# Batch-norm statistics moved into the prep stage, and the product-key Vector pipeline run two tiles ahead

A Trainium2 kernel in raw Bass, reviewed for correctness before it was run.

## The reference

~~~python
import numpy as np
import jax
import jax.numpy as jnp
def _softmax(x, axis=-1):
    return jax.nn.softmax(x, axis=axis)
def _gelu(x):
    return jax.nn.gelu(x, approximate=True)
def _silu(x):
    return jax.nn.silu(x)
def _sigmoid(x):
    return jax.nn.sigmoid(x)
def _layernorm(x, axis=-1, eps=1e-05):
    m = jnp.mean(x, axis=axis, keepdims=True)
    v = jnp.var(x, axis=axis, keepdims=True)
    return (x - m) / jnp.sqrt(v + eps)
def _scatter_add(tgt, idx, src, axis=0):
    return tgt.at[idx].add(src)
def _segment_sum(src, seg, n):
    return jax.ops.segment_sum(src, seg, n)
kernel_name = 'mk_macaron_d2_jaxref_r8_503637'
def setup_inputs(seed: int=0):
    np.random.seed(seed)
    _w = jnp.asarray
    def _L0_attn_setup():
        import jax, jax.numpy as jnp
        import numpy as np
        NUM_HEADS = 16
        D_MODEL = 128
        HEAD_DIM = D_MODEL // NUM_HEADS
        WINDOW = 64
        SCALE = 8.0 / HEAD_DIM
        LN_EPS = 1e-05
        def _layernorm(t, gamma, beta):
            mu = jnp.mean(t, axis=-1, keepdims=True)
            var = jnp.var(t, axis=-1, keepdims=True)
            return (t - mu) * jax.lax.rsqrt(var + LN_EPS) * gamma + beta
        key = jax.random.key(seed)
        ks = jax.random.split(key, 4)
        x = jax.random.normal(ks[0], (4, 1024, D_MODEL), dtype=jnp.float32)
        W_qkv = jax.random.normal(ks[1], (D_MODEL, 3 * D_MODEL), dtype=jnp.float32) * D_MODEL ** (-0.5)
        ln_gamma = jnp.ones((HEAD_DIM,), dtype=jnp.float32)
        ln_beta = jnp.zeros((HEAD_DIM,), dtype=jnp.float32)
        W_proj = jax.random.normal(ks[2], (D_MODEL, D_MODEL), dtype=jnp.float32) * D_MODEL ** (-0.5)
        b_proj = jax.random.normal(ks[3], (D_MODEL,), dtype=jnp.float32) * 0.02
        return {'x': x, 'W_qkv': W_qkv, 'ln_gamma': ln_gamma, 'ln_beta': ln_beta, 'W_proj': W_proj, 'b_proj': b_proj}
    _L0_attn_in = _L0_attn_setup()
    def _L0_ffn_setup():
        import jax, jax.numpy as jnp
        import numpy as np
        D_MODEL = 128
        M = 64
        INNER = 16
        key = jax.random.key(seed)
        ks = jax.random.split(key, 9)
        def init(k, shape, fan_in):
            bound = 1.0 / np.sqrt(fan_in)
            return jax.random.uniform(k, shape, jnp.float32, -bound, bound)
        x = jax.random.normal(ks[0], (16, 512, D_MODEL), dtype=jnp.float32)
        Win = init(ks[1], (D_MODEL, M), D_MODEL)
        bin_ = init(ks[2], (M,), D_MODEL)
        W1 = init(ks[3], (M, INNER), 1)
        b1 = init(ks[4], (M, INNER), 1)
        W2 = init(ks[5], (M, INNER), INNER)
        b2 = init(ks[6], (M,), INNER)
        Wout = init(ks[7], (M, D_MODEL), M)
        bout = init(ks[8], (D_MODEL,), M)
        return {'x': x, 'Win': Win, 'bin_': bin_, 'W1': W1, 'b1': b1, 'W2': W2, 'b2': b2, 'Wout': Wout, 'bout': bout}
    _L0_ffn_in = _L0_ffn_setup()
    def _L1_attn_setup():
        import jax, jax.numpy as jnp
        import numpy as np
        D_MODEL = 128
        N_HEADS = 16
        TOP_FACTOR = 5
        key = jax.random.key(seed)
        ks = jax.random.split(key, 9)
        B, L, D = (2, 512, D_MODEL)
        s = 0.02
        return {'x': jax.random.normal(ks[0], (B, L, D), dtype=jnp.float32), 'Wq': jax.random.normal(ks[1], (D, D), dtype=jnp.float32) * s, 'bq': jnp.zeros((D,), dtype=jnp.float32), 'Wk': jax.random.normal(ks[2], (D, D), dtype=jnp.float32) * s, 'bk': jnp.zeros((D,), dtype=jnp.float32), 'Wv': jax.random.normal(ks[3], (D, D), dtype=jnp.float32) * s, 'bv': jnp.zeros((D,), dtype=jnp.float32), 'Wo': jax.random.normal(ks[4], (D, D), dtype=jnp.float32) * s, 'bo': jnp.zeros((D,), dtype=jnp.float32)}
    _L1_attn_in = _L1_attn_setup()
    def _L1_ffn_setup():
        import jax, jax.numpy as jnp
        import numpy as np
        TOPK = 8
        BN_EPS = 1e-05
        key = jax.random.key(seed)
        ks = jax.random.split(key, 5)
        b, n, d = (2, 128, 128)
        h, nk, kd = (8, 32, 128)
        ne = nk * nk
        scale = 0.02
        return {'inputs': jax.random.normal(ks[0], (b, n, d), jnp.float32), 'gamma': jnp.ones((d,), jnp.float32), 'beta': jnp.zeros((d,), jnp.float32), 'w_q': jax.random.normal(ks[1], (2 * h * kd, d), jnp.float32) * scale, 'keys': jax.random.normal(ks[2], (h, nk, 2, kd), jnp.float32) * scale, 'key_in': jax.random.normal(ks[3], (ne, d), jnp.float32) * scale, 'key_out': jax.random.normal(ks[4], (ne, d), jnp.float32) * scale}
    _L1_ffn_in = _L1_ffn_setup()
    _d = {'L0_attn_x': _L0_attn_in['x'], 'L0_attn_W_qkv': _L0_attn_in['W_qkv'], 'L0_attn_ln_gamma': _L0_attn_in['ln_gamma'], 'L0_attn_ln_beta': _L0_attn_in['ln_beta'], 'L0_attn_W_proj': _L0_attn_in['W_proj'], 'L0_attn_b_proj': _L0_attn_in['b_proj'], 'L0_ffn_Win': _L0_ffn_in['Win'], 'L0_ffn_bin_': _L0_ffn_in['bin_'], 'L0_ffn_W1': _L0_ffn_in['W1'], 'L0_ffn_b1': _L0_ffn_in['b1'], 'L0_ffn_W2': _L0_ffn_in['W2'], 'L0_ffn_b2': _L0_ffn_in['b2'], 'L0_ffn_Wout': _L0_ffn_in['Wout'], 'L0_ffn_bout': _L0_ffn_in['bout'], 'L1_attn_Wq': _L1_attn_in['Wq'], 'L1_attn_bq': _L1_attn_in['bq'], 'L1_attn_Wk': _L1_attn_in['Wk'], 'L1_attn_bk': _L1_attn_in['bk'], 'L1_attn_Wv': _L1_attn_in['Wv'], 'L1_attn_bv': _L1_attn_in['bv'], 'L1_attn_Wo': _L1_attn_in['Wo'], 'L1_attn_bo': _L1_attn_in['bo'], 'L1_ffn_gamma': _L1_ffn_in['gamma'], 'L1_ffn_beta': _L1_ffn_in['beta'], 'L1_ffn_w_q': _L1_ffn_in['w_q'], 'L1_ffn_keys': _L1_ffn_in['keys'], 'L1_ffn_key_in': _L1_ffn_in['key_in'], 'L1_ffn_key_out': _L1_ffn_in['key_out']}
    _x0 = _d['L0_attn_x']
    _d['L0_attn_x'] = jax.random.normal(jax.random.fold_in(jax.random.key(seed), 1), (16, 256, 128), dtype=_x0.dtype)
    del _x0
    return _d
def reference(L0_attn_x, L0_attn_W_qkv, L0_attn_ln_gamma, L0_attn_ln_beta, L0_attn_W_proj, L0_attn_b_proj, L0_ffn_Win, L0_ffn_bin_, L0_ffn_W1, L0_ffn_b1, L0_ffn_W2, L0_ffn_b2, L0_ffn_Wout, L0_ffn_bout, L1_attn_Wq, L1_attn_bq, L1_attn_Wk, L1_attn_bk, L1_attn_Wv, L1_attn_bv, L1_attn_Wo, L1_attn_bo, L1_ffn_gamma, L1_ffn_beta, L1_ffn_w_q, L1_ffn_keys, L1_ffn_key_in, L1_ffn_key_out):
    def _L0_attn_ref(x, W_qkv, ln_gamma, ln_beta, W_proj, b_proj):
        import jax, jax.numpy as jnp
        import numpy as np
        NUM_HEADS = 16
        D_MODEL = 128
        HEAD_DIM = D_MODEL // NUM_HEADS
        WINDOW = 64
        SCALE = 8.0 / HEAD_DIM
        LN_EPS = 1e-05
        def _layernorm(t, gamma, beta):
            mu = jnp.mean(t, axis=-1, keepdims=True)
            var = jnp.var(t, axis=-1, keepdims=True)
            return (t - mu) * jax.lax.rsqrt(var + LN_EPS) * gamma + beta
        B, N, C = x.shape
        nw = N // WINDOW
        xw = x.reshape(B * nw, WINDOW, C)
        qkv = (xw @ W_qkv).reshape(B * nw, WINDOW, 3, NUM_HEADS, HEAD_DIM)
        q, k, v = (qkv[:, :, 0], qkv[:, :, 1], qkv[:, :, 2])
        q = _layernorm(q, ln_gamma, ln_beta)
        k = _layernorm(k, ln_gamma, ln_beta)
        attn = jnp.einsum('bqhd,bkhd->bhqk', q * SCALE, k)
        attn = jax.nn.softmax(attn, axis=-1)
        out = jnp.einsum('bhqk,bkhd->bqhd', attn, v).reshape(B * nw, WINDOW, C)
        out = out @ W_proj + b_proj
        return out.reshape(B, N, C)
    def _L0_ffn_ref(x, Win, bin_, W1, b1, W2, b2, Wout, bout):
        import jax, jax.numpy as jnp
        import numpy as np
        D_MODEL = 128
        M = 64
        INNER = 16
        s = jnp.einsum('btd,dm->btm', x, Win) + bin_
        h = jax.nn.relu(s[..., None] * W1 + b1)
        g = jnp.einsum('btmh,mh->btm', h, W2) + b2
        out = jnp.einsum('btm,md->btd', g, Wout) + bout
        return out
    def _L1_attn_ref(x, Wq, bq, Wk, bk, Wv, bv, Wo, bo):
        import jax, jax.numpy as jnp
        import numpy as np
        D_MODEL = 128
        N_HEADS = 16
        TOP_FACTOR = 5
        B, L, D = x.shape
        H = N_HEADS
        hd = D // H
        BH = B * H
        top_u = max(1, L // TOP_FACTOR)
        def proj(W, b):
            y = x @ W.T + b
            return y.reshape(B, L, H, hd).transpose(0, 2, 1, 3).reshape(BH, L, hd)
        Q = proj(Wq, bq)
        K = proj(Wk, bk)
        V = proj(Wv, bv)
        query_norms = jnp.linalg.norm(Q, axis=2)
        _, top_idx = jax.lax.top_k(query_norms, top_u)
        Q_sel = jnp.take_along_axis(Q, top_idx[:, :, None], axis=1)
        scale = 1.0 / hd ** 0.5
        scores = jnp.einsum('bud,bld->bul', Q_sel, K) * scale
        attn = jax.nn.softmax(scores, axis=-1)
        out_sel = jnp.einsum('bul,bld->bud', attn, V)
        out_full = jnp.zeros((BH, L, hd), dtype=x.dtype)
        out_full = out_full.at[jnp.arange(BH)[:, None], top_idx].set(out_sel)
        out = out_full.reshape(B, H, L, hd).transpose(0, 2, 1, 3).reshape(B, L, D)
        return out @ Wo.T + bo
    def _L1_ffn_ref(inputs, gamma, beta, w_q, keys, key_in, key_out):
        import jax, jax.numpy as jnp
        import numpy as np
        TOPK = 8
        BN_EPS = 1e-05
        b, n, d = inputs.shape
        h, nk, _, kd = keys.shape
        k = TOPK
        x = inputs.reshape(b * n, d)
        mu = jnp.mean(x, axis=0)
        var = jnp.mean(jnp.square(x - mu), axis=0)
        xn = (x - mu) * jax.lax.rsqrt(var + BN_EPS) * gamma + beta
        q = (xn @ w_q.T).reshape(b, n, 2, h, kd).transpose(2, 0, 1, 3, 4)
        sim = jnp.einsum('pbnhd,hkpd->pbnhk', q, keys)
        s, i = jax.lax.top_k(sim, k)
        sx, sy = (s[0], s[1])
        ix, iy = (i[0], i[1])
        all_scores = (sx[..., :, None] + sy[..., None, :]).reshape(b, n, h, k * k)
        all_idx = (ix[..., :, None] * nk + iy[..., None, :]).reshape(b, n, h, k * k)
        scores, pk = jax.lax.top_k(all_scores, k)
        idx = jnp.take_along_axis(all_idx, pk, axis=-1)
        w_down = key_in[idx]
        w_up = key_out[idx]
        o = jnp.einsum('bnd,bnhkd->bnhk', inputs, w_down)
        o = jax.nn.gelu(o, approximate=False) * jax.nn.softmax(scores, axis=-1)
        return jnp.einsum('bnhk,bnhkd->bnd', o, w_up)
    x = L0_attn_x
    x = x + 0.5 * _L0_ffn_ref(_layernorm(x, axis=-1), L0_ffn_Win, L0_ffn_bin_, L0_ffn_W1, L0_ffn_b1, L0_ffn_W2, L0_ffn_b2, L0_ffn_Wout, L0_ffn_bout)
    x = x + _L0_attn_ref(_layernorm(x, axis=-1), L0_attn_W_qkv, L0_attn_ln_gamma, L0_attn_ln_beta, L0_attn_W_proj, L0_attn_b_proj)
    x = x + 0.5 * _L0_ffn_ref(_layernorm(x, axis=-1), L0_ffn_Win, L0_ffn_bin_, L0_ffn_W1, L0_ffn_b1, L0_ffn_W2, L0_ffn_b2, L0_ffn_Wout, L0_ffn_bout)
    x = x + 0.5 * _L1_ffn_ref(_layernorm(x, axis=-1), L1_ffn_gamma, L1_ffn_beta, L1_ffn_w_q, L1_ffn_keys, L1_ffn_key_in, L1_ffn_key_out)
    x = x + _L1_attn_ref(_layernorm(x, axis=-1), L1_attn_Wq, L1_attn_bq, L1_attn_Wk, L1_attn_bk, L1_attn_Wv, L1_attn_bv, L1_attn_Wo, L1_attn_bo)
    x = x + 0.5 * _L1_ffn_ref(_layernorm(x, axis=-1), L1_ffn_gamma, L1_ffn_beta, L1_ffn_w_q, L1_ffn_keys, L1_ffn_key_in, L1_ffn_key_out)
    return x
_drawn_inputs = setup_inputs
def setup_inputs(seed=0):
    import zlib
    import numpy as np
    out = dict(_drawn_inputs(seed))
    spreads = {'L0_attn_ln_gamma': (1.0, 0.2),
     'L0_attn_ln_beta': (0.0, 0.1),
     'L1_attn_bq': (0.0, 0.8),
     'L1_attn_bk': (0.0, 0.8),
     'L1_attn_bv': (0.0, 0.8),
     'L1_attn_bo': (0.0, 0.1),
     'L1_ffn_gamma': (1.0, 0.6),
     'L1_ffn_beta': (0.0, 0.8)}
    factors = {'L0_attn_b_proj': 3.181,
     'L0_ffn_bin_': 8.0,
     'L1_attn_Wq': 6.629,
     'L1_attn_Wk': 8.0,
     'L1_attn_Wv': 8.0,
     'L1_attn_Wo': 5.731,
     'L1_ffn_w_q': 8.0,
     'L1_ffn_keys': 8.0,
     'L1_ffn_key_in': 8.0,
     'L1_ffn_key_out': 8.0}
    for name, (base, spread) in spreads.items():
        noise = np.random.default_rng([zlib.crc32(name.encode()), seed]).standard_normal(out[name].shape)
        drawn = base * np.exp(spread * noise) if base else spread * noise
        out[name] = jnp.asarray(drawn.astype(out[name].dtype))
    for name, factor in factors.items():
        out[name] = (out[name] * factor).astype(out[name].dtype)
    return out
~~~

## The kernel before

This version passed the check below.

Parts that the change does not touch are left out, as marked.

~~~python
import concourse.bass as bass
from concourse import mybir
from contextlib import ExitStack
import numpy as np
P = 128
D = 128
BATCH, SEQ = 16, 256
T = BATCH * SEQ
NT = T // P
HEADS, HD = 16, 8
WIN = 64
GT = 4
NG = NT // GT
GW = GT * P
NP_ = NT // 2
M_FF, INNER = 64, 16
NJ = INNER // 2
TOP_U = SEQ // 5
PH, NK, KD, TOPK = 8, 32, 128, 8
NE = NK * NK
NCH = NE // P
LN_EPS = 1e-5
STAGES = 6
JPE = 3
SLOTS = 64
PAIRS = HEADS // 2
def build(nc, A, out):
    fp32 = mybir.dt.float32
    ALU = mybir.AluOpType
    ACT = mybir.ActivationFunctionType
    X = mybir.AxisListType.X
    ctx = ExitStack()
    with ctx:
        def sb(name, shape):
            return ctx.enter_context(nc.sbuf_tensor(name, shape, fp32))
        def sem(name):
            return ctx.enter_context(nc.semaphore(name))
# ... lines 38 to 103 left out
        bank = [ctx.enter_context(nc.psum_tensor(f"bank{i}", [P, 512], fp32)) for i in range(8)]
# ... lines 105 to 168 left out
        OSTEP = 48
# ... lines 170 to 174 left out
        NPAIR = NT // 2
# ... lines 176 to 204 left out
        FAR = 1e15
        SPREAD = 60.0
        def keyed(par, q):
            return bank[par][:, q * 256:(q + 1) * 256].rearrange("p (h k) -> p k h", h=PH)
        def twice(kh):
            return kh.unsqueeze(3).to_broadcast([P, NK, PH, 2])
        def best2(par, q):
            return top8[:, par, q * PH:(q + 1) * PH, 0:2].unsqueeze(1).to_broadcast([P, NK, PH, 2])
        def rowblock(par, b):
            return rows5[:, par, b, :].rearrange("p (k h r) -> p k h r", h=PH, r=2)
        keysn, o = cut(20000, 4, P)
# ... lines 216 to 219 left out
        NWF, NW = 14, 28
        SET_W2O = 3 + JPE
        SET_FFN = SET_W2O + 2
        SET_W1T = SET_FFN + 3
        SET_KEYS = SET_W1T + 1
        SET_ALL = SET_KEYS + 3
        @block.sync
        def _(sp):
# ... lines 228 to 232 left out
            for g in range(NG):
                sp.dma_start(x_sb[:, g * GT:(g + 1) * GT, :], xv[:, g * GT:(g + 1) * GT, :]).then_inc(s_x, 16)
            sp.dma_start(ident[:, :], A["c_ident"]).then_inc(s_id, 16)
            for r in range(2):
# ... lines 237 to 269 left out
            for n in range(2 * NT):
                sp.wait_ge(pk["T"], 2 * n + 1)
                for c in range(4):
                    r = slice(c * NK, (c + 1) * NK)
# ... lines 274 to 276 left out
            for g in range(4):
                sp.dma_start(ov[:, g * 8:(g + 1) * 8, :], x_sb[:, g * 8:(g + 1) * 8, :]).then_inc(s_out, 16)
            sp.wait_ge(s_out, 64)
        @block.gpsimd
        def _(pool):
# ... lines 282 to 286 left out
            def head_keys_0(s):
# ... lines 288 to 298 left out
                def for_qk(u, par):
                    if not inside(u):
                        return
                    if not (isinstance(u, int) and u < 2):
                        pool.wait_ge(s["qk"], u - 1)
                    nc.gpsimd.tensor_copy(xq0[:, par, :], xT[:, bass.ds(u * SEQ, SEQ)]).then_inc(s["xq"], 1)
                def for_v(u, par):
                    if not inside(u):
                        return
                    if not (isinstance(u, int) and u < 2):
                        pool.wait_ge(s["v"], u - 1)
                    nc.gpsimd.tensor_copy(xv0[:, par, :], xT[:, bass.ds(u * SEQ, SEQ)]).then_inc(s["xv"], 1)
                def sequence(u, par):
                    masked(u + 2, par)
# ... lines 313 to 323 left out
            def values(s):
                nc.gpsimd.tensor_copy(xs1, xT[:, 0:SEQ]).then_inc(s["xs"], 1)
                with pool.Fori(1, NP_) as b:
                    pool.wait_ge(s["qv"], b)
                    nc.gpsimd.tensor_copy(xs1, xT[:, bass.ds(b * SEQ, SEQ)]).then_inc(s["xs"], 1)
            def product_keys(s, f):
                pool.wait_ge(s["bsc"], 2 * f + 2)
                def normed(n, par):
# ... lines 332 to 334 left out
                    if not (f == 0 and isinstance(n, int) and n < 1):
                        pool.wait_ge(s["zt"], base + n)
                    nc.gpsimd.tensor_copy(xs5, xT[:, bass.ds(n * P, P)]).then_inc(s["xs"], 1)
                    pool.wait_ge(s["xs"], base + n + 1)
                    pool.sem_inc(s_go, 1)
# ... lines 340 to 355 left out
                def threshold(n, par):
# ... lines 357 to 364 left out
                    nc.gpsimd.tensor_tensor(both, both, wmask, ALU.mult).then_inc(s["W"], 1)
                def tile(n, par, gpar, ahead=True):
                    threshold(n, par)
                    if not (isinstance(n, int) and n < 2):
# ... lines 369 to 375 left out
                with pool.Fori(1, NPAIR // 2 - 1) as q:
                    for c in range(4):
                        tile(4 * q + c, c % 2, 1 - c // 2)
                for n in range(NT - 4, NT):
                    tile(n, n % 2, 1 - n // 2 % 2, ahead=False)
                combine(NT - 2, 0, 1)
                combine(NT - 1, 1, 1)
            nc.gpsimd.memset(rowsD[:, :, :, :], 0.0).then_inc(pk["dz"], 1)
            pool.sem_inc(pk["cg"], 2)
            for k in range(STAGES):
                s = pr
                pool.wait_ge(s["tr"], 2 + (k + 1) * NG)
                if k == 0 or k == 2:
                    pool.wait_ge(s_set, SET_FFN)
                    add_row(ffn_add, ff["cb"])
                if k == 1:
                    pool.wait_ge(s_w, 16 * NW)
                    add_row(bproj_bc, L0["cb"])
                    pool.wait_ge(s["ev"], 2 + (k + 1) * NG)
                    head_keys_0(L0)
                if k == 4:
                    add_row(bo_bc, L1["cb"])
                    pool.wait_ge(s["ev"], 2 + (k + 1) * NG)
                    values(L1)
                if k == 3 or k == 5:
                    pool.wait_ge(pr["ev"], 2 + (k + 1) * NG)
                    product_keys(pk, (k - 3) // 2)
        @block.vector
        def _(dve):
            dve.sem_inc(pk["x"], 1)
            dve.sem_inc(ff["x"], 2)
            dve.sem_inc(L0["sub"], 4)
            dve.sem_inc(L1["x"], 1)
            def setup_ffn():
# ... lines 410 to 412 left out
                nc.vector.tensor_tensor(b1e[:, :], b1e[:, :], b1c[:, :], ALU.add).then_inc(s_set, 1)
                nc.vector.tensor_copy(b2r[:, :], b2c[:, 0:1].to_broadcast([M_FF, P])).then_inc(s_set, 1)
                for j in range(JPE):
                    nc.vector.tensor_scalar(w2o[:, j, :], wout2[:, :], w2c[:, j:j + 1], None,
# ... lines 417 to 421 left out
            def setup_rest():
# ... lines 423 to 433 left out
                nc.vector.scalar_tensor_tensor(wqk[:, :].rearrange("p (h d) -> p h d", d=HD),
                                               wmean[:, :].unsqueeze(2).to_broadcast([P, 2 * HEADS, HD]), -1.0 / HD, w,
                                               ALU.mult, ALU.add).then_inc(L0["wc"], 1)
                dve.wait_ge(L0["hm"], 3)
# ... lines 438 to 441 left out
                nc.vector.tensor_copy(keysT, bank[2][:, :]).then_inc(s_set, 1)
                for half in range(2):
                    nc.vector.tensor_copy(kinT[:, :, :, 16 * half:16 * (half + 1)].rearrange("p j c i -> p i c j"),
                                          bank[3 + half][:, :].rearrange("p (i c j) -> p i c j", c=4, j=NCH)).then_inc(s_set, 1)
                dve.wait_ge(s_ps, 3)
                nc.vector.tensor_copy(weff[:, :], bank[5][:, :]).then_inc(s_set, 1)
                dve.wait_ge(s_set, SET_ALL)
            def statistics(first, count, s, updated):
                dve.wait_ge(s["x"], updated)
                dve.sem_inc(s_go, 1)
                for t in range(count):
                    nc.vector.bn_stats(stats[:, bass.ds(first + t, 1), :],
                                       x_sb[:, bass.ds(first + t, 1), :]).then_inc(pr["stat"], 1)
            def prep(k):
                s, base = pr, k * NG
                if k == 0:
                    dve.wait_ge(s_x, 16 * NG)
                    with dve.Fori(0, NT) as n:
                        nc.vector.bn_stats(stats[:, bass.ds(n, 1), :], x_sb[:, bass.ds(n, 1), :]).then_inc(s["stat"], 1)
                dve.wait_ge(s["stat"], (k + 1) * NT)
                even, odd = stats[:, :, 1], stats[:, :, 4]
                nc.vector.tensor_tensor(negmean[:, :], even, odd, ALU.add).then_inc(s["aggr"], 1)
                nc.vector.tensor_tensor(mdiff[:, :], even, odd, ALU.subtract).then_inc(s["aggr"], 1)
                nc.vector.tensor_tensor(vareps[:, :], stats[:, :, 2], stats[:, :, 5], ALU.add).then_inc(s["aggr"], 1)
                dve.wait_ge(s["aggr"], 3 * (k + 1))
                nc.vector.tensor_scalar(negmean[:, :], negmean[:, :], -0.5, None, ALU.mult).then_inc(s["nm"], 1)
                nc.vector.scalar_tensor_tensor(mdiff[:, :], mdiff[:, :], 0.25, mdiff[:, :], ALU.mult,
                                               ALU.mult).then_inc(s["sq"], 1)
                nc.vector.tensor_scalar(vareps[:, :], vareps[:, :], 1.0 / D, LN_EPS, ALU.mult,
                                        ALU.add).then_inc(s["sq"], 1)
                dve.wait_ge(s["sq"], 2 * (k + 1))
                nc.vector.tensor_tensor(vareps[:, :], vareps[:, :], mdiff[:, :], ALU.add).then_inc(s["ve"], 1)
                dve.wait_ge(s["sd"], k + 1)
                nc.vector.reciprocal(rstd[:, :], stdev[:, :]).then_inc(s["rstd"], 1)
                dve.wait_ge(s["rstd"], k + 1)
                dve.wait_ge(s["nm"], k + 1)
                def normalise(n, par):
                    dve.wait_ge(s["tr"], base + n + 1)
                    for t in range(GT):
                        c = n * GT + t
                        last = nc.vector.tensor_scalar(xn[:, par, t, :], x_sb[:, bass.ds(c, 1), :],
                                                       negmean[:, bass.ds(c, 1)], rstd[:, bass.ds(c, 1)],
                                                       ALU.add, ALU.mult)
                    last.then_inc(s["xn"], 1)
                with dve.Fori(0, NG // 2) as i:
                    for par in range(2):
                        normalise(2 * i + par, par)
            def ffn(s, f):
                base = f * NG
                def sums(g, par):
                    if not (isinstance(g, int) and g < 2 and f == 0):
                        dve.wait_ge(s["o"], base + g + 1)
                    for i in range(NJ - JPE):
                        j = JPE + i
                        dve.wait_ge(s["h"], NJ * (base + g) + i + 1)
                        if i == 0:
                            nc.vector.tensor_scalar(hsum[:, par, :], h_ff[:, par, j, :], w2c[:, j:j + 1], None,
                                                    ALU.mult).then_inc(s["hs"], 1)
                        else:
                            dve.wait_ge(s["hs"], (NJ - JPE) * (base + g) + i)
                            nc.vector.scalar_tensor_tensor(hsum[:, par, :], h_ff[:, par, j, :], w2c[:, j:j + 1],
                                                           hsum[:, par, :], ALU.mult, ALU.add).then_inc(s["hs"], 1)
                def update(g, par):
                    dve.wait_ge(s["o"], base + g + 3)
                    dve.wait_ge(s["cb"], base + g + 1)
                    xg = x_sb[:, bass.ds(g * GT, GT), :].rearrange("p a b -> p (a b)")
                    nc.vector.scalar_tensor_tensor(xg, bank[4 + par][:, :], 0.5, xg, ALU.mult,
                                                   ALU.add).then_inc(s["x"], 1)
                    statistics(g * GT, GT, s, base + g + 3)
                sums(0, 0)
                with dve.Fori(0, NG // 2 - 1) as i:
                    sums(2 * i + 1, 1)
                    update(2 * i, 0)
                    sums(2 * i + 2, 0)
                    update(2 * i + 1, 1)
                sums(NG - 1, 1)
                update(NG - 2, 0)
                update(NG - 1, 1)
            def l0(s):
                def inside(u):
                    return not isinstance(u, int) or 0 <= u < NP_
                def spread(u):
                    if not inside(u):
# ... lines 525 to 528 left out
                def scale(u):
                    if not inside(u):
                        return
                    dve.wait_ge(s["y0"], u + 1)
                    nc.vector.tensor_tensor(step0, root0, root0, ALU.mult).then_inc(s["nt"], 1)
                    dve.wait_ge(s["nt"], 2 * u + 1)
                    nc.vector.scalar_tensor_tensor(step0, var0, LN_EPS, step0, ALU.add, ALU.mult).then_inc(s["nt"], 1)
                    dve.wait_ge(s["nt"], 2 * u + 2)
                    nc.vector.scalar_tensor_tensor(rs0, step0, -3.0, root0, ALU.add, ALU.mult).then_inc(s["rs"], 1)
                    dve.wait_ge(s["rs"], u + 1)
                    nc.vector.tensor_tensor(qn0.rearrange("p a (h d) -> p (a h) d", d=HD),
                                            bank[4][:, :].rearrange("p (h d) -> p h d", d=HD),
                                            rs0.unsqueeze(2).to_broadcast([P, 64, HD]), ALU.mult).then_inc(s["qn"], 1)
                def values(u, par):
                    if not inside(u):
# ... lines 544 to 558 left out
                def less_max(u, t):
                    if not inside(u):
                        return
                    for hh in range(2):
                        at = 4 * u + 2 * t + hh
                        sv = bank[2 * t + hh][:, :].rearrange("p (h k) -> p h k", k=WIN)
                        dve.wait_ge(s["mx"], at + 1)
                        if not (isinstance(u, int) and u == 0):
                            dve.wait_ge(s["pt"], at - 3)
                        nc.vector.tensor_tensor(E0[:, t, hh, :].rearrange("p (h k) -> p h k", k=WIN), sv,
                                                mx0[:, 2 * t + hh, :].unsqueeze(2).to_broadcast([P, 8, WIN]),
                                                ALU.subtract).then_inc(s["sub"], 1)
                def normalise(u):
                    if not inside(u):
                        return
# ... lines 574 to 577 left out
                    for t in range(2):
                        last = nc.vector.tensor_tensor(on0[:, t, :].rearrange("p (h d) -> p h d", d=HD),
                                                       ov[:, t, :, 0:HD],
                                                       rec0[:, t, :].unsqueeze(2).to_broadcast([P, HEADS, HD]),
                                                       ALU.mult)
                    last.then_inc(s["on"], 1)
                def update(u):
                    if not inside(u):
                        return
                    dve.wait_ge(s["y"], u + 1)
                    xu = x_sb[:, bass.ds(2 * u, 2), :].rearrange("p a b -> p (a b)")
                    nc.vector.tensor_tensor(xu, bank[6][:, 0:2 * P], xu, ALU.add).then_inc(s["x"], 1)
                    statistics(2 * u, 2, s, u + 1)
# ... lines 591 to 611 left out
            def l1(s):
# ... lines 613 to 652 left out
                def project(b, par):
# ... lines 654 to 656 left out
                    qv = bank[7][:, :].rearrange("p (c j d) -> p c j d", c=2, j=2)
                    nc.vector.tensor_tensor(Qn, qv[:, :, 0, :], bq_bc[:, :].unsqueeze(1).to_broadcast([P, 2, D]),
                                            ALU.add).then_inc(s["Qn"], 1)
                    if not (isinstance(b, int) and b < 2):
                        dve.wait_ge(s["pv"], b - 1)
                    for c in range(2):
# ... lines 663 to 667 left out
                def one_hot(b, par):
                    if not inside(b):
                        return
                    if not (isinstance(b, int) and b < 2):
                        dve.wait_ge(s["sT"], 4 * b - 4)
                    for c in range(2):
                        last = nc.vector.tensor_tensor(
                            S1[:, par, c, :].rearrange("p (h s) -> p h s", s=SLOTS),
                            slots[:, :].unsqueeze(1).to_broadcast([P, HEADS, SLOTS]),
                            rk[:, c, bass.ds(b * HEADS, HEADS)].unsqueeze(2).to_broadcast([P, HEADS, SLOTS]),
                            ALU.is_equal)
                    last.then_inc(s["S"], 1)
                def gathered(b):
# ... lines 681 to 683 left out
                    nc.vector.scalar_tensor_tensor(
                        QM1.rearrange("p (j s) -> p j s", s=SLOTS),
                        bank[1][:, 0:4 * SLOTS].rearrange("p (j s) -> p j s", s=SLOTS), HD ** -0.5,
                        hm4[:, :].unsqueeze(2).to_broadcast([P, 4, SLOTS]),
                        ALU.mult, ALU.mult).then_inc(s["QM"], 1)
                def maximum(b, i):
# ... lines 690 to 701 left out
                def evacuate(b, i):
# ... lines 703 to 705 left out
                    nc.vector.tensor_copy(PT1[:, 2 * i:2 * i + 2, :, :].rearrange("p a b c -> p (a b c)"),
                                          bank[4 + i][:, :]).then_inc(s["pev"], 1)
                def normalise(b):
                    if not inside(b):
                        return
# ... lines 711 to 714 left out
                    dve.wait_ge(s["rec"], 2 * b + 1)
                    nc.vector.tensor_tensor(rec1, rec1, vmask[:, :].unsqueeze(1).to_broadcast([P, PAIRS, 2]),
                                            ALU.mult).then_inc(s["rec"], 1)
                    dve.wait_ge(s["rec"], 2 * b + 2)
                    nc.vector.tensor_tensor(O1[:, :, 0:2 * HD].rearrange("p g (r d) -> p g r d", r=2),
                                            ov[:, :, :, 0:HD], rec1.unsqueeze(3).to_broadcast([P, PAIRS, 2, HD]),
                                            ALU.mult).then_inc(s["on"], 1)
                def update(b):
                    if not inside(b):
                        return
                    dve.wait_ge(s["y"], b + 1)
                    xu = x_sb[:, bass.ds(2 * b, 2), :].rearrange("p a b -> p (a b)")
                    nc.vector.tensor_tensor(xu, bank[0][:, 0:2 * P], xu, ALU.add).then_inc(s["x"], 1)
                    statistics(2 * b, 2, s, b + 2)
                def sequence(b, par):
                    maximum(b, 1)
                    maximum(b, 0)
                    slots_3(b, par)
                    normalise(b - 1)
                    maximum(b, 3)
                    maximum(b, 2)
                    evacuate(b, 1)
                    evacuate(b, 0)
                    gathered(b + 1)
                    one_hot(b + 2, par)
                    update(b - 1)
                    project(b + 2, par)
                dve.wait_ge(s["rk"], 2)
                dve.wait_ge(s["oz"], 1)
                dve.wait_ge(s["vb"], 1)
                sequence(-2, 0)
                sequence(-1, 1)
                sequence(0, 0)
                with dve.Fori(0, NP_ // 2 - 2) as i:
                    sequence(2 * i + 1, 1)
                    sequence(2 * i + 2, 0)
                for b in range(NP_ - 3, NP_ + 1):
                    sequence(b, b % 2)
            def product_keys(s, f):
                base = f * NT
                dve.wait_ge(pr["ev"], 2 + (2 * f + 4) * NG)
                for g in range(NG):
                    last = nc.vector.bn_stats(bnst[:, g, :], xT[:, g * GW:(g + 1) * GW])
                last.then_inc(s["bst"], 1)
                dve.wait_ge(s["bst"], f + 1)
                nc.vector.bn_aggr(bnmv, bnst.rearrange("p a b -> p (a b)")).then_inc(s["bag"], 1)
                dve.wait_ge(s["bag"], f + 1)
                nc.vector.tensor_scalar(bnve, bnmv[:, 1:2], LN_EPS, None, ALU.add).then_inc(s["bve"], 1)
                dve.wait_ge(s["bsd"], f + 1)
                nc.vector.reciprocal(bnrs, bnsd).then_inc(s["brs"], 1)
                dve.wait_ge(s["brs"], 2 * f + 1)
                nc.vector.tensor_tensor(bna, pg[:, :], bnrs, ALU.mult).then_inc(s["bsc"], 1)
                dve.wait_ge(s["bsc"], 2 * f + 1)
                nc.vector.tensor_tensor(bnrs, bnmv[:, 0:1], bna, ALU.mult).then_inc(s["brs"], 1)
                dve.wait_ge(s["brs"], 2 * f + 2)
                nc.vector.tensor_tensor(bnb, pb_[:, :], bnrs, ALU.subtract).then_inc(s["bsc"], 1)
                def front(n, par):
                    dve.wait_ge(s["sim"], base + n + 1)
                    dve.sem_inc(s_go, 1)
                    for c in range(2 * PH):
                        last = nc.vector.max(top8[:, par, c, :], bank[par][:, c * NK:(c + 1) * NK])
                    last.then_inc(s["m8"], 1)
                    dve.wait_ge(s["m8"], base + n + 1)
                    nc.vector.tensor_copy(topP, top8[:, par, :, :]).then_inc(s["tp"], 1)
                    nc.vector.tensor_tensor(xmask, keyed(par, 0),
                                            top8[:, par, 0:PH, 1].unsqueeze(1).to_broadcast([P, NK, PH]),
                                            ALU.is_ge).then_inc(s["xm"], 1)
                    dve.wait_ge(s["tp"], base + n + 1)
                    x8, y8 = top8[:, par, 0:PH, :], topP[:, PH:2 * PH, :]
                    def rank_sums(at, a, na, b, nb):
                        m = max(na, nb)
                        xa = x8[:, :, a:a + na].to_broadcast([P, PH, m]) if na < m else x8[:, :, a:a + na]
                        yb = y8[:, :, b:b + nb].to_broadcast([P, PH, m]) if nb < m else y8[:, :, b:b + nb]
                        return nc.vector.tensor_tensor(cand[:, :, at:at + m], xa, yb, ALU.add)
                    rank_sums(0, 0, 1, 0, 8)
                    rank_sums(8, 1, 1, 0, 4)
                    rank_sums(12, 2, 6, 0, 1)
                    rank_sums(18, 2, 2, 1, 1).then_inc(s["cand"], 1)
                    nc.vector.tensor_tensor(eq1, top8[:, par, :, 1], topP[:, :, 0],
                                            ALU.is_equal).then_inc(s["eq"], 1)
                    dve.wait_ge(s["cand"], base + n + 1)
                    dve.sem_inc(s_go, 1)
                    for h in range(PH):
                        last = nc.vector.max(c8[:, h, :], cand[:, h, :])
                    last.then_inc(s["c8"], 1)
                    dve.wait_ge(s["eq"], base + n + 1)
                    dve.wait_ge(s["xm"], base + n + 1)
                    nc.vector.scalar_tensor_tensor(top8[:, par, :, 1], eq1, -FAR, top8[:, par, :, 1], ALU.mult,
                                                   ALU.add).then_inc(s["fx"], 1)
                    nc.vector.scalar_tensor_tensor(xrest, xmask, -FAR, keyed(par, 0), ALU.mult,
                                                   ALU.add).then_inc(s["xp"], 1)
                    dve.wait_ge(s["c8"], base + n + 1)
                    nc.vector.tensor_scalar(guard, c8[:, :, 0], -1.0, SPREAD, ALU.mult, ALU.add).then_inc(s["gd"], 1)
                    dve.wait_ge(s["fx"], base + n + 1)
                    nc.vector.tensor_tensor(rowblock(par, 2), twice(keyed(par, 1)), best2(par, 0),
                                            ALU.add).then_inc(s["sr"], 1)
                    dve.wait_ge(s["gd"], base + n + 1)
                    nc.vector.scalar_tensor_tensor(negT[:, par, :], c8[:, :, 7], -1.0, guard, ALU.mult,
                                                   ALU.min).then_inc(s["nt"], 1)
                    dve.wait_ge(s["nt"], base + n + 1)
                    nc.vector.tensor_tensor(cz[:, par, :, :], c8, negT[:, par, :].unsqueeze(2).to_broadcast([P, PH, 8]),
                                            ALU.add).then_inc(s["cz"], 1)
                def turn(n, par):
                    dve.wait_ge(s["W"], base + n + 1)
                    dve.wait_ge(s["Os"], base + n + 1)
                    if not (f == 0 and isinstance(n, int) and n < 2):
                        dve.wait_ge(s["tok"], 2 * (base + n) - 2)
                    for q in (1, 0):
                        nc.vector.transpose(rowsT[:, par, q, :],
                                            rows5[:, par, 2 * q:2 * q + 2, :].rearrange("p b (k e) -> p k b e", e=16)
                                            ).then_inc(s["T"], 1)
                def back(n, par):
                    dve.wait_ge(s["xp"], base + n + 1)
                    nc.vector.tensor_tensor(rowblock(par, 1), twice(xrest), best2(par, 1), ALU.add).then_inc(s["sr"], 1)
                    nc.vector.tensor_tensor(rowblock(par, 0), twice(keyed(par, 0)), best2(par, 0),
                                            ALU.is_equal).then_inc(s["O"], 1)
                    nc.vector.tensor_tensor(rowblock(par, 3), twice(keyed(par, 1)), best2(par, 1),
                                            ALU.is_equal).then_inc(s["O"], 1)
                    dve.wait_ge(s["ez"], base + n + 1)
                    nc.vector.tensor_reduce(zsum, cz[:, par, :, :], X, ALU.add).then_inc(s["z"], 1)
                    dve.wait_ge(s["z"], base + n + 1)
                    nc.vector.reciprocal(rz[:, par, :], zsum).then_inc(s["rz"], 1)
                def update(m, par):
                    dve.wait_ge(s["y"], base + m + 1)
                    xm = x_sb[:, bass.ds(m, 1), :].rearrange("p a b -> p (a b)")
                    nc.vector.scalar_tensor_tensor(xm, bank[6][:, par * D:(par + 1) * D], 0.5, xm, ALU.mult,
                                                   ALU.add).then_inc(s["x"], 1)
                    if f == 0:
                        statistics(m, 1, s, m + 2)
                def tile(i, par, ahead=True, done=True):
                    if ahead:
                        front(i + 1, 1 - par)
                    turn(i, par)
                    if ahead:
                        back(i + 1, 1 - par)
                    if done:
                        update(i - 2, par)
                front(0, 0)
                back(0, 0)
                tile(0, 0, done=False)
                tile(1, 1, done=False)
                with dve.Fori(1, NPAIR - 1) as p:
                    tile(2 * p, 0)
                    tile(2 * p + 1, 1)
                tile(NT - 2, 0)
                tile(NT - 1, 1, ahead=False)
                update(NT - 2, 0)
                update(NT - 1, 1)
            for k in range(STAGES):
                prep(k)
                if k == 0:
                    setup_ffn()
                if k == 1:
                    setup_rest()
                if k in (0, 2):
                    ffn(ff, k // 2)
                if k == 1:
                    l0(L0)
                if k == 4:
                    l1(L1)
                if k in (3, 5):
                    product_keys(pk, (k - 3) // 2)
        @block.scalar
        def _(act):
            def prep(k):
                s, base = pr, k * NG
                act.wait_ge(s["ve"], k + 1)
                nc.scalar.activation(stdev[:, :], vareps[:, :], ACT.Sqrt).then_inc(s["sd"], 1)
                with act.Fori(0, NG // 2) as i:
                    for par in range(2):
                        n = 2 * i + par
                        act.wait_ge(s["tr"], base + n + 3)
                        nc.scalar.activation(xT[:, bass.ds(n * GW, GW)], bank[6 + par][:, :],
                                             ACT.Copy).then_inc(s["ev"], 1)
            def ffn(s, f):
                base = f * NG
                with act.Fori(0, NG // 2) as i:
                    for par in range(2):
                        g = 2 * i + par
                        act.wait_ge(s["s"], base + g + 1)
                        act.wait_ge(s["o"], base + g + 1)
# ... lines 896 to 898 left out
            def l0(s):
# ... lines 900 to 918 left out
                def keys(u):
                    if not inside(u):
                        return
                    act.wait_ge(s["qt"], u + 1)
                    if not (isinstance(u, int) and u == 0):
                        act.wait_ge(s["kM"], u)
                    nc.scalar.activation(kR0, bank[4][:, 2 * P:4 * P], ACT.Copy).then_inc(s["kT"], 1)
# ... lines 926 to 1032 left out
            def product_keys(s, f):
# ... lines 1034 to 1036 left out
                def exponentials(n, par):
                    act.wait_ge(s["cz"], base + n + 1)
                    flat = cz[:, par, :, :].rearrange("p h k -> p (h k)")
                    nc.scalar.activation(flat, flat, ACT.Exp).then_inc(s["ez"], 1)
                    act.wait_ge(s["sr"], 2 * (base + n) + 2)
                    act.sem_inc(s_go, 1)
                    both = rows5[:, par, 1:3, :].rearrange("p b (k h r) -> p b k h r", h=PH, r=2)
# ... lines 1044 to 1106 left out
        def _(pe):
# ... lines 1108 to 1132 left out
            def prep(k):
# ... lines 1134 to 1140 left out
                with pe.Fori(0, NG // 2) as i:
                    for par in range(2):
                        n = 2 * i + par
                        pe.wait_ge(s["xn"], base + n + 1)
                        pe.wait_ge(s["ev"], base + n + 1)
                        for t in range(GT):
                            last = nc.tensor.transpose(bank[6 + par][:, t * P:(t + 1) * P], xn[:, par, t, :],
                                                       ident[:, :])
                        last.then_inc(s["tr"], 1)
                pe.wait_ge(s["ev"], 2 + (k + 1) * NG)
            def ffn(s, f):
                base = f * NG
                def project_in(n, par):
                    nc.tensor.matmul(bank[2 + par][:, :], win2[:, :, :].rearrange("p a b -> p (a b)"),
                                     xT[:, bass.ds(n * GW, GW)], start=True, stop=True).then_inc(s["s"], 1)
                def project_out(n, par):
                    pe.wait_ge(s["h"], NJ * (base + n + 1))
# ... lines 1158 to 1176 left out
            def l0(s):
# ... lines 1178 to 1190 left out
                def values(u, par):
                    if not inside(u):
                        return
                    pe.wait_ge(s["xv"], u + 1)
                    pe.wait_ge(s["qn"], min(u + 2, NP_) if isinstance(u, int) else u + 2)
                    for w in range(4):
                        for r in range(2):
# ... lines 1198 to 1260 left out
                def outputs(u):
# ... lines 1262 to 1264 left out
                    pe.wait_ge(s["cb"], NG)
                    pe.wait_ge(s["pe"], min(4 * u + 10, 4 * NP_ + 2) if isinstance(u, int) else 4 * u + 10)
                    for t in range(2):
                        last = nc.tensor.matmul(bank[6][:, t * D:(t + 1) * D], oT0[:, t * P:(t + 1) * P],
# ... lines 1269 to 1292 left out
            def l1(s):
                pe.wait_ge(s_set, SET_W1T)
                for half in range(2):
                    for b in range(8):
# ... lines 1297 to 1302 left out
                        if b >= 1:
                            pe.wait_ge(s["psq"], n)
                            nc.tensor.matmul(bank[2 + half][:, 0:SEQ], headsel[:, b - 1, :], sq1[:, 1 - par, :],
                                             start=(b == 1), stop=False).then_inc(s["sq_used"], 1)
                    pe.wait_ge(s["psq"], half * 8 + 8)
                    nc.tensor.matmul(bank[2 + half][:, 0:SEQ], headsel[:, 7, :], sq1[:, 1, :], start=False,
# ... lines 1309 to 1428 left out
                def scatter(b, par):
# ... lines 1430 to 1433 left out
                    pe.wait_ge(s["sTv"], b + 1)
                    pe.wait_ge(s["vb"], min(b + 4, NP_ + 1) if isinstance(b, int) else b + 4)
                    rows = O1.rearrange("p g k -> p (g k)")
                    for odd in range(2):
# ... lines 1438 to 1476 left out
            def product_keys(s, f):
# ... lines 1478 to 1512 left out
                def outputs(m, par):
# ... lines 1514 to 1520 left out
                    last.then_inc(s["y"], 1)
                def sequence(p, before=True, ahead=2):
                    if before:
                        outputs(2 * p - 2, 0)
# ... lines 1525 to 1570 left out
_INS = ['L0_attn_x', 'L0_attn_W_qkv', 'L0_attn_ln_gamma', 'L0_attn_ln_beta', 'L0_attn_W_proj', 'L0_attn_b_proj',
# ... lines 1572 to 1585 left out
def kernel(**inputs):
# ... lines 1587 to 1593 left out
    for name, a in named.items():
        arrays[f"in_{name}_dram"] = a
        args[name] = nc.dram_tensor(f"in_{name}_dram", a.shape, _mybir.dt.from_np(a.dtype), kind="ExternalInput").ap()
    out = nc.dram_tensor("out_0_dram", (BATCH, SEQ, D), _mybir.dt.float32, kind="ExternalOutput").ap()
# ... lines 1598 to 1601 left out
~~~

## The change

The eight batch-norm `bn_stats` passes over `xT` move from the start of `product_keys` into `prep`, interleaved with an unrolled `normalise`. They then fill Vector time that was spent waiting for transposes. In the product-key stage, `front` and `back` now run for tile i+2 instead of i+1, so the exponentials, mask and scaling of a tile have a whole extra tile to finish before `turn` needs them. Writes into parity buffers that tile i may still be using move from `front` to `back`, behind the waits in `turn`.

~~~diff
--- before.py
+++ after.py
@@ -474,19 +474,26 @@
                 dve.wait_ge(s["sd"], k + 1)
                 nc.vector.reciprocal(rstd[:, :], stdev[:, :]).then_inc(s["rstd"], 1)
                 dve.wait_ge(s["rstd"], k + 1)
                 dve.wait_ge(s["nm"], k + 1)
+                def feature_statistics(n):
+                    dve.wait_ge(s["ev"], 2 + base + n + 1)
+                    last = nc.vector.bn_stats(bnst[:, n, :], xT[:, n * GW:(n + 1) * GW])
+                    if n == NG - 1:
+                        last.then_inc(pk["bst"], 1)
                 def normalise(n, par):
                     dve.wait_ge(s["tr"], base + n + 1)
                     for t in range(GT):
                         c = n * GT + t
-                        last = nc.vector.tensor_scalar(xn[:, par, t, :], x_sb[:, bass.ds(c, 1), :],
-                                                       negmean[:, bass.ds(c, 1)], rstd[:, bass.ds(c, 1)],
-                                                       ALU.add, ALU.mult)
+                        last = nc.vector.tensor_scalar(xn[:, par, t, :], x_sb[:, c, :], negmean[:, c:c + 1],
+                                                       rstd[:, c:c + 1], ALU.add, ALU.mult)
                     last.then_inc(s["xn"], 1)
-                with dve.Fori(0, NG // 2) as i:
-                    for par in range(2):
-                        normalise(2 * i + par, par)
+                for n in range(NG):
+                    normalise(n, n % 2)
+                    if k in (3, 5) and n > 0:
+                        feature_statistics(n - 1)
+                if k in (3, 5):
+                    feature_statistics(NG - 1)
             def ffn(s, f):
                 base = f * NG
                 def sums(g, par):
                     if not (isinstance(g, int) and g < 2 and f == 0):
@@ -751,12 +758,8 @@
                 for b in range(NP_ - 3, NP_ + 1):
                     sequence(b, b % 2)
             def product_keys(s, f):
                 base = f * NT
-                dve.wait_ge(pr["ev"], 2 + (2 * f + 4) * NG)
-                for g in range(NG):
-                    last = nc.vector.bn_stats(bnst[:, g, :], xT[:, g * GW:(g + 1) * GW])
-                last.then_inc(s["bst"], 1)
                 dve.wait_ge(s["bst"], f + 1)
                 nc.vector.bn_aggr(bnmv, bnst.rearrange("p a b -> p (a b)")).then_inc(s["bag"], 1)
                 dve.wait_ge(s["bag"], f + 1)
                 nc.vector.tensor_scalar(bnve, bnmv[:, 1:2], LN_EPS, None, ALU.add).then_inc(s["bve"], 1)
@@ -804,17 +807,8 @@
                     nc.vector.scalar_tensor_tensor(xrest, xmask, -FAR, keyed(par, 0), ALU.mult,
                                                    ALU.add).then_inc(s["xp"], 1)
                     dve.wait_ge(s["c8"], base + n + 1)
                     nc.vector.tensor_scalar(guard, c8[:, :, 0], -1.0, SPREAD, ALU.mult, ALU.add).then_inc(s["gd"], 1)
-                    dve.wait_ge(s["fx"], base + n + 1)
-                    nc.vector.tensor_tensor(rowblock(par, 2), twice(keyed(par, 1)), best2(par, 0),
-                                            ALU.add).then_inc(s["sr"], 1)
-                    dve.wait_ge(s["gd"], base + n + 1)
-                    nc.vector.scalar_tensor_tensor(negT[:, par, :], c8[:, :, 7], -1.0, guard, ALU.mult,
-                                                   ALU.min).then_inc(s["nt"], 1)
-                    dve.wait_ge(s["nt"], base + n + 1)
-                    nc.vector.tensor_tensor(cz[:, par, :, :], c8, negT[:, par, :].unsqueeze(2).to_broadcast([P, PH, 8]),
-                                            ALU.add).then_inc(s["cz"], 1)
                 def turn(n, par):
                     dve.wait_ge(s["W"], base + n + 1)
                     dve.wait_ge(s["Os"], base + n + 1)
                     if not (f == 0 and isinstance(n, int) and n < 2):
@@ -823,8 +817,17 @@
                         nc.vector.transpose(rowsT[:, par, q, :],
                                             rows5[:, par, 2 * q:2 * q + 2, :].rearrange("p b (k e) -> p k b e", e=16)
                                             ).then_inc(s["T"], 1)
                 def back(n, par):
+                    dve.wait_ge(s["fx"], base + n + 1)
+                    nc.vector.tensor_tensor(rowblock(par, 2), twice(keyed(par, 1)), best2(par, 0),
+                                            ALU.add).then_inc(s["sr"], 1)
+                    dve.wait_ge(s["gd"], base + n + 1)
+                    nc.vector.scalar_tensor_tensor(negT[:, par, :], c8[:, :, 7], -1.0, guard, ALU.mult,
+                                                   ALU.min).then_inc(s["nt"], 1)
+                    dve.wait_ge(s["nt"], base + n + 1)
+                    nc.vector.tensor_tensor(cz[:, par, :, :], c8, negT[:, par, :].unsqueeze(2).to_broadcast([P, PH, 8]),
+                                            ALU.add).then_inc(s["cz"], 1)
                     dve.wait_ge(s["xp"], base + n + 1)
                     nc.vector.tensor_tensor(rowblock(par, 1), twice(xrest), best2(par, 1), ALU.add).then_inc(s["sr"], 1)
                     nc.vector.tensor_tensor(rowblock(par, 0), twice(keyed(par, 0)), best2(par, 0),
                                             ALU.is_equal).then_inc(s["O"], 1)
@@ -842,22 +845,23 @@
                     if f == 0:
                         statistics(m, 1, s, m + 2)
                 def tile(i, par, ahead=True, done=True):
                     if ahead:
-                        front(i + 1, 1 - par)
+                        front(i + 2, par)
                     turn(i, par)
                     if ahead:
-                        back(i + 1, 1 - par)
+                        back(i + 2, par)
                     if done:
                         update(i - 2, par)
-                front(0, 0)
-                back(0, 0)
+                for n in range(2):
+                    front(n, n)
+                    back(n, n)
                 tile(0, 0, done=False)
                 tile(1, 1, done=False)
                 with dve.Fori(1, NPAIR - 1) as p:
                     tile(2 * p, 0)
                     tile(2 * p + 1, 1)
-                tile(NT - 2, 0)
+                tile(NT - 2, 0, ahead=False)
                 tile(NT - 1, 1, ahead=False)
                 update(NT - 2, 0)
                 update(NT - 1, 1)
             for k in range(STAGES):
~~~

## The check

The check is the build for the chip, then a run in the instruction-level simulator with its race detector on. The run must end, and the outputs must be finite and agree with the reference within bounds. The ways it can end:

A. it passes
B. a data race: two accesses to the same memory (SBUF, PSUM or DRAM) that nothing orders, a PSUM bank conflict among them
C. a semaphore race: a wait that different increments can meet, or an increment or clear that is not ordered with a wait and can change what the wait sees
D. deadlock or hang: instructions wait on each other for ever, whether the build finds the cycle, the simulator stops, or the run times out
E. NaN or inf turns up in an output or on the way
F. wrong values: finite, but they differ from the reference by more than the check allows
G. a read of memory that was never written or still holds another tile's data, or an access out of bounds
H. the build refuses the kernel: no space, an operand or instruction that the hardware rules do not allow, or a check of the builder such as low-precision accumulation
I. the chip stops the program with an error

## The review, before the run

**Engine order in the product-key stage (least trusted).**
- `tile(i)` now runs `front(i+2)`, `turn(i)`, `back(i+2)`, `update(i-2)`. Vector therefore needs `sim(i+2)` before `turn(i)`, and `ez(i+2)` before `update(i-2)`.
- `pk["x"]` starts at 1, which suggests that PE's `outputs(m)` waits for `update(m-1)`. PE must then issue `sim(2p+2)` before `outputs(2p-1)` and before any matmul that needs `turn(2p)`.
- The old order demanded one tile less of lookahead.
- `sequence(p, before=True, ahead=2)` opens with `outputs(2 * p - 2, 0)`. The Pool loop ends with four tiles at `ahead=False`, so normalised input appears to run two pairs ahead. That fits scores one pair ahead, which is enough.
- ScalarE must not place work that depends on `turn(i+1)` before `exponentials(i+2)`. The rest of the PE and ScalarE order is not shown, so a cycle cannot be excluded.

**Parity buffers, `front(i+2, par)` before `turn(i, par)`.**
- `front` now writes only `top8[:, par]` and single-copy scratch: `topP`, `xmask`, `cand`, `eq1`, `c8`, `xrest`, `guard`. Every reader shown is Vector, and `front(n)` is still followed by `back(n)` before the next `front`.
- `rowblock(par, 2)`, `negT[:, par]` and `cz[:, par]` have readers on other engines. All three moved to `back`, after `turn(i)` has waited on `W` and `Os` at `base + n + 1`. Tile i's mask and scaling are finished by then.
- `rz[:, par]` is also written after that point.
- `rows5[:, par]` is read by the two transposes in `turn(i)` and rewritten right after by `back(i+2)`. This is write-after-read on one in-order engine, with no new semaphore between. It should be safe, and it is the likeliest spot for a race complaint.

**Read-after-write inside Vector.** The moved code keeps `fx`, `gd` and `nt` waits. `c8` was already awaited in `front`. `xp` still precedes the use of `xrest`.

**PSUM `bank[par]`.** The last reads remain the two `is_equal` operations that raise `O`. The moved `rowblock(par, 2)` read comes before them, so a release that waits for both `O` increments still covers it.

**Counts.**
- The ramp does tiles 0 and 1. `tile(0)` and `tile(1)` do 2 and 3. The loop p = 1..14 does 4..31. The last two tiles use `ahead=False`.
- That gives 32 fronts and 32 backs. Updates are 0..29 in the tiles plus 30 and 31 at the end.
- `sr` still rises twice per tile, so `2 * (base + n) + 2` holds. The `tok` wait is unchanged.

**Statistics in `prep`.**
- `feature_statistics(n)` waits `ev >= 2 + base + n + 1`, the evacuation of group n, given the initial 2. ScalarE writes other groups meanwhile, so the ranges are disjoint.
- The last wait is `2 + (k+1)*NG`, the value removed from `product_keys` for k = 3 and 5.
- `bst` rises once per f, at n = 7, and `bn_aggr` waits f + 1.
- No cycle: `feature_statistics(n-1)` follows `normalise(n)`. Group n-1 needs only `normalise(n-1)` and the evacuation of n-3.
- `bnst` looks like a slice of shared scratch and is now written while `xn` is live. Earlier-stage users on PE and ScalarE precede the first evacuation. An overlap with `xn` would be a fault, but the layout is not shown.

**Shapes.** `x_sb[:, c, :]` is [P, D], matching `xn[:, par, t, :]`. `negmean[:, c:c+1]` is a [P, 1] scalar. Group width 512 is unchanged for `bn_stats`.

**Numerics.** The arithmetic is the same in the same order per tile, so finite inputs give the same values.

The careful split of `front` and `back` suggests that the hazards were worked through. The main doubt is a hang from the unseen engine orders.

A 0.66, B 0.09, C 0.02, D 0.17, E 0.01, F 0.02, G 0.02, H 0.01, I 0.00

Forecast: A

## The result

The version failed with a data race.

~~~text
RaceCondition: Single-core race (core 0)
WRITE(work) without proper synchronization with prior op READ(work) which is DVE instruction #844, but this WRITE is only synchronized with DVE instructions through #841.
Prior Instruction I-2657 : DVE StreamTranspose wait:S[pk_Os]>=1 out=[dt.float32@work_set+7432:[[26000, 128], [1, 1024]]] in=[dt.float32@work_set+2312:[[26000, 128], [16, 32], [512, 2], [1, 16]]]  update:S[pk_T]++1
Current Instruction I-2660 : DVE TensorTensor wait:S[pk_fx]>=3 out=[dt.float32@work_set+2312:[[26000, 128], [1, 512]]] in=[dt.float32@bank0_set+256:[[512, 128], [1, 32], [32, 8], [0, 2]], dt.float32@work_set+440:[[26000, 128], [0, 32], [8, 8], [1, 2]]] op=AluOpType.add  update:S[pk_sr]++1
~~~

## The repair

A later version passed the same check. Against the failing version:

~~~diff
--- before.py
+++ after.py
@@ -812,27 +812,32 @@
                     dve.wait_ge(s["W"], base + n + 1)
                     dve.wait_ge(s["Os"], base + n + 1)
                     if not (f == 0 and isinstance(n, int) and n < 2):
                         dve.wait_ge(s["tok"], 2 * (base + n) - 2)
                     for q in (1, 0):
                         nc.vector.transpose(rowsT[:, par, q, :],
                                             rows5[:, par, 2 * q:2 * q + 2, :].rearrange("p b (k e) -> p k b e", e=16)
                                             ).then_inc(s["T"], 1)
                 def back(n, par):
-                    dve.wait_ge(s["fx"], base + n + 1)
-                    nc.vector.tensor_tensor(rowblock(par, 2), twice(keyed(par, 1)), best2(par, 0),
-                                            ALU.add).then_inc(s["sr"], 1)
+                    again = not (f == 0 and isinstance(n, int) and n < 2)
                     dve.wait_ge(s["gd"], base + n + 1)
                     nc.vector.scalar_tensor_tensor(negT[:, par, :], c8[:, :, 7], -1.0, guard, ALU.mult,
                                                    ALU.min).then_inc(s["nt"], 1)
                     dve.wait_ge(s["nt"], base + n + 1)
                     nc.vector.tensor_tensor(cz[:, par, :, :], c8, negT[:, par, :].unsqueeze(2).to_broadcast([P, PH, 8]),
                                             ALU.add).then_inc(s["cz"], 1)
+                    dve.wait_ge(s["fx"], base + n + 1)
+                    if again:
+                        dve.wait_ge(s["T"], 2 * (base + n) - 3)
+                    nc.vector.tensor_tensor(rowblock(par, 2), twice(keyed(par, 1)), best2(par, 0),
+                                            ALU.add).then_inc(s["sr"], 1)
+                    if again:
+                        dve.wait_ge(s["T"], 2 * (base + n) - 2)
                     dve.wait_ge(s["xp"], base + n + 1)
                     nc.vector.tensor_tensor(rowblock(par, 1), twice(xrest), best2(par, 1), ALU.add).then_inc(s["sr"], 1)
                     nc.vector.tensor_tensor(rowblock(par, 0), twice(keyed(par, 0)), best2(par, 0),
                                             ALU.is_equal).then_inc(s["O"], 1)
                     nc.vector.tensor_tensor(rowblock(par, 3), twice(keyed(par, 1)), best2(par, 1),
                                             ALU.is_equal).then_inc(s["O"], 1)
                     dve.wait_ge(s["ez"], base + n + 1)
                     nc.vector.tensor_reduce(zsum, cz[:, par, :, :], X, ALU.add).then_inc(s["z"], 1)
                     dve.wait_ge(s["z"], base + n + 1)
~~~

## Which parts matter

Each of these was run through the same check:

- only the part of the repair at lines 821 to 823 (from `dve.wait_ge(s["fx"], base + n + 1)`) of the failing version: deadlocked ("DeadlockException: Deadlock detected! / simulate(): machine quiescent with 7 timeline(s) still parked — deadlock: /   core 0 I-109: parked on SemWait { wait: SyncWait { sync_type: semaphore, id: 226, ant_name: Some("pk_T"), wait_mode: sem_ge_imm, wait_value: Some(3), wait_reg: None }, receive_overhead_ns: 0 }")

## Why

**The fault.** The tool names two Vector instructions of the first pass.
- The prior one is a StreamTranspose that waits `S[pk_Os]>=1`. This is `turn(0, 0)`, where `base + n + 1` is 1. It is the q = 1 transpose, which reads blocks 2 and 3 of `rows5[:, 0]`: start 2312, two blocks 512 apart.
- The current one is a TensorTensor that waits `S[pk_fx]>=3`. This is `back(2, 0)`, which writes `rowblock(0, 2)`: the same start 2312, 512 elements.

Nothing awaited between the two shows that the transpose has finished reading.

**Why the wait falls short.** As the message reads, the checker credits a wait on a Vector semaphore with every Vector instruction up to the one that raised it, hence "only synchronized with DVE instructions through #841". In `tile(0, 0)` the order is `front(2, 0)`, `turn(0, 0)`, `back(2, 0)`. `front` ends with three instructions, which raise `fx`, `xp` and `gd`. The q = 1 transpose follows. The tool numbers it #844, so by this count those three are #841, #842 and #843, and the `fx` wait reaches exactly #841. It stops three instructions short of the read.

**Why the old version passed.** There the block-2 write stood in `front`, and `front(n)` came in `tile(n-1)`, after `turn(n-2)`. The instruction that raised `fx` for tile n therefore already followed the transposes of the same parity, and the wait covered them as a side effect. Running two tiles ahead put `front(n)` before `turn(n-2)`, and the cover was gone.

**The other blocks.** In the failing code the writes of blocks 1, 0 and 3 come after `dve.wait_ge(s["nt"], base + n + 1)`. Its producer, the `negT` operation, stands in `back` after both transposes. By the same rule those writes are ordered. This is read from the code, not run separately.

**The repair.** It makes two changes, and each orders the block-2 write on paper.
- It adds waits on `T`, which rises twice per tile. For m = n − 2, the q = 1 transpose raises it to 2(base+m)+1 = 2(base+n)−3, the value awaited before block 2. The q = 0 transpose raises it to 2(base+n)−2, awaited before blocks 1, 0 and 3. `again` skips the waits for the first two tiles of the first pass, where no earlier transpose exists.
- It moves `negT` and `cz` ahead of the block-2 write, so the `nt` wait now precedes that write too.

A `T` wait is a real completion wait on the reader, so the repair orders the accesses rather than hiding the report. By the checker's rule the reordering alone might have sufficed, and so might the first `T` wait alone. Neither was run alone. The second `T` wait looks redundant after the `nt` wait; not run either.

**The part that was run.** Lines 821 to 823 alone swap the `fx` wait and the block-2 write for the definition of `again`. `sr` then rises once per tile instead of twice.
- Backs 0, 1 and 2 bring it to 3.
- ScalarE's `exponentials(1)` waits for `2 * (base + n) + 2` = 4.
- The fourth increment lies in `back(3)`, which follows `turn(1)` in Vector order.
- Vector stops before that, in `back(2)`: it waits there for `ez` at 3, which `exponentials(2)` raises, presumably after `exponentials(1)` on ScalarE; the order of the ScalarE tiles is left out.

`T` thus stays at 2, which fits the parked wait for 3; `sp.wait_ge(pk["T"], 2 * n + 1)` at n = 1 is such a wait. The run shows only that this fragment is not a repair by itself.

The `bn_stats` move, the unrolled `normalise` and the new ramp are untouched by the repair and passed with it.

## On a chip

Harm on a chip is not shown. The Trainium skill, in "VectorE: DVE Perf Modes", says the gap between Vector operations is not a data-visibility fence and reports stale same-engine read-after-write, but nothing shown measures a Vector write overtaking an earlier Vector read, and here the q = 0 transpose also runs between the two. What is certain is that the checker objects.

## The review in hindsight

The review found the place and dismissed it: "This is write-after-read on one in-order engine, with no new semaphore between. It should be safe, and it is the likeliest spot for a race complaint." It assumed that in-order issue orders a read before a later write, gave B 0.09 and forecast A.

The kernel itself does not lean on that assumption. Vector waits on its own `fx`, `gd`, `nt`, `xp` and `z` before it reads those results, which are read-after-write waits. Its waits on `eq` and `xm` also stand before the operation that raises `fx`, which overwrites the column of `top8` that both producers read.

The line "The moved code keeps `fx`, `gd` and `nt` waits" checked them only as read-after-write waits. Listing the Vector order `fx`, `xp`, `gd`, transpose, transpose, block-2 write would have shown that the `fx` wait reaches back only to before `turn`. The same list for the old order shows it reaching past the transposes. That is what the change removed.

The review also put its least trust in the unseen engine orders, where no fault appeared.

## What to carry to other kernels

When a software pipeline is deepened, recheck every same-engine reuse of a buffer: a wait that covered the old reader only because its producer stood later in program order may now have a producer that stands before that reader. For each overwrite, name the last reader on each engine and check which wait shows that this reader has finished; an increment raised by the reader itself, as `T` is here, is the direct evidence. An increment by a `sem_inc`, or by a later DMA, does not show that its engine's earlier compute has finished, unless that engine had already waited for it or drained. In-order issue on one engine did not satisfy the race detector here. Moving a write that carries an increment also moves a count, and dropping that write here led to a deadlock.
